# A change to a kernel

A Trainium2 kernel in raw Bass. Each change is traced through the code before it is run; then its result is given, and at the end why.

## The inputs

The reference program's inputs, by name, type and shape:

~~~text
x: float32 [128, 32, 128]
condB_theta: float32 [128]
condB_phi: float32 [128]
itok_B_0_7: int32 [128]
itok_B_0_15: int32 [128]
condB_safetyscore: float32 [128]
L1_cond_Wi: float32 [8, 128, 512]
L1_cond_bi: float32 [8, 512]
L1_cond_Wo: float32 [8, 512, 128]
L1_cond_bo: float32 [8, 128]
L1_cond_gamma: float32 [8, 128]
L1_cond_beta: float32 [8, 128]
L2_cond_down_W: float32 [32, 128]
L2_cond_down_b: float32 [32]
L2_cond_up_W: float32 [128, 32]
L2_cond_up_b: float32 [128]
L2_cond_expert_W: float32 [16, 32, 32]
L2_cond_expert_b: float32 [16, 32]
L2_cond_domain_emb: float32 [16, 32]
L2_cond_ln_gamma: float32 [128]
L2_cond_ln_beta: float32 [128]
L3_cond_U: float32 [128, 32]
L3_cond_V: float32 [128, 32]
L3_cond_safety_bias: float32 [128]
L3_cond_gate_w1: float32 [32, 128]
L3_cond_gate_b1: float32 [32]
L3_cond_gate_w2: float32 [1, 32]
L3_cond_gate_b2: float32 [1]
L3_cond_resp_w: float32 [128, 32]
L3_cond_resp_b: float32 [128]
~~~

## The kernel

This version passes the check below. Parts that the changes do not touch are left out, as marked.

~~~python
import concourse.bass as bass
from concourse import mybir
from contextlib import ExitStack
def cond_seq_program(nc, x, expert1_col, expert1_row, expert2_col, expert2_row, angles, l1_w, l1_vec,
                     dom_w, rows, ln_rows, const_f, tokmask, params, param_at, out):
    f32, bf16, i32 = mybir.dt.float32, mybir.dt.bfloat16, mybir.dt.int32
    ALU, ACT, AX = mybir.AluOpType, mybir.ActivationFunctionType, mybir.AxisListType
    B, S, D = x.shape
    E1 = l1_w.shape[2]
    E3 = 3 * E1
    IC = l1_w.shape[3] // D
    A = param_at["down_wt"][2]
    E2 = dom_w.shape[0]
    R = param_at["gate_w1t"][2]
    Q = 4
    W = (B + E1 * (Q - 1)) // Q
    NSLOT = W * Q
    WP = -(-W // 4) * 4
    NP = 128
    SC = 8
    NX = S // SC
    PS = 3
    NPERM = (S + PS - 1) // PS
    NK = 4
    NY = 4
    GPQ = 4
    NQ = B * S // (NP * GPQ)
    TQ = NP * GPQ
    TWO_PI_HI, TWO_PI_LO = 6.28125, 0.0019353071795864769
    MAGIC = float(3 * 2 ** 22)
    EPS1, EPS2, EPS3 = 1e-12, 1e-5, 1e-8
    KNOB = min(max(1.0, 0.1), 1.0)
# ... lines 33 to 38 left out
    with ctx:
        def sb(name, shape, dt=f32):
            return ctx.enter_context(nc.sbuf_tensor(name, shape, dt))
        def sem(name):
            return ctx.enter_context(nc.semaphore(name))
        cst = sb("cst", [NP, c_n])
        def const(name, p=NP):
            a, b = c_at[name]
            return cst[0:p, a:b]
# ... lines 48 to 51 left out
        def param(name):
            p, a, n = param_at[name]
            return prm[0:p, a:a + n]
        safety, uv_s, uvt_s, bi_s = param("safety"), param("uv"), param("uv_t"), param("l1_bi")
        dwt, db4, ut4 = param("down_wt"), param("down_b4"), param("up_t4")
        dbt, det, lnc = param("dom_b"), param("dom_e"), param("ln_cols")
# ... lines 58 to 61 left out
        bank = sb("bank", [D, 2, E1, IC * D])
# ... lines 63 to 72 left out
        oh1r = sb("oh1r", [E3, B])
        oh2r = sb("oh2r", [E2, B])
        cnt = sb("cnt", [E3, 4])
        start4 = sb("start4", [E3, 1])
# ... lines 77 to 86 left out
        ve, rstd = sb("ve", [NP, 2]), sb("rstd", [NP, 2])
        yg = sb("yg", [NP, D])
        y1 = sb("y1", [NP, NY, D])
        mhalf = sb("mhalf", [NP, GPQ])
        phalf = sb("phalf", [NP, 1])
        Z, Zp, Zs = sb("Z", [2 * A, 2 * A]), sb("Zp", [2 * A, 2 * A]), sb("Zs", [2 * A, 2 * A])
        gsv = sb("gsv", [2 * A, 8])
        dG = sb("dG", [B, A * A])
        dW = sb("dW", [NP, B // Q, Q, A])
        biasT = sb("biasT", [NP, B // Q])
        x1k = xb[:, :, :].rearrange("p s d -> p (s d)").rearrange("p (i n) -> p i n", i=NQ)
        x1T = sb("x1T", [D, 2, TQ])
        hid = sb("hid", [NP, 2, GPQ * S])
        eobd = sb("eobd", [NP, GPQ, Q, S])
        r2 = sb("r2", [NP, 2, TQ])
        bst2, mv2 = sb("bst2", [NP, GPQ, 6]), sb("mv2", [NP, 2, GPQ, 2])
        ln2s = sb("ln2s", [NP, 2, 4, GPQ])
        y2 = sb("y2", [NP, 2, TQ])
        lnr = sb("lnr", [NP, 2, D])
# ... lines 106 to 110 left out
        M = sb("M", [D, D])
        rrow = sb("rrow", [1, 8, D])
        rsp = sb("rsp", [1, 2, 3, D], bf16)
        rb3, ones3 = sb("rb3", [3, 2, D], bf16), sb("ones3", [3, NP], bf16)
        hb2 = sb("hb2", [NP, 1])
        zeros = sb("zeros", [NP, 512])
# ... lines 117 to 122 left out
        oS = sb("oS", [NP, 2, GPQ, D])
        bk = [ctx.enter_context(nc.psum_tensor(f"bank{i}", [128, 512], f32)) for i in range(8)]
        names = """ld_const ld_ids ld_ang ld_mask ld_prm ld_wi ld_wo ld_vec ld_rows ld_ids2 ids_f oh1_done oh1r_done oh2r_done
            cnt_done wcount_a wcount_done start_mm start_done end_done ohw_a ohw_done rank_mm rank_done
            base_mm base_done place_done placed_done pl_mm pl_done ew_mm ew_done row_mm row_done bi_mm bi_done
            ang_a ang_b ang_c ang_d ang_e trig_done nst_done rot_a rot_done perm_mm perm_act perm_dve
            wi_staged mm1_done gelu_done mm2_done oh16_done bo24_done bst_done mv_done ve_done rstd_done yg_done y1_done
            half_done junk_done gram_mm z_done piv_done zs_done gpow_done t0_done gadd_done grec_done t_done
            diag_done dpow_done dadd_done drec_done ts_done post_pe post_cp e2f_a e2f_done e2g_done
            dG_done dwd_done dW_zero dW_done bias_mm bias_done eobd_zero zeros_done xp_done x1T_done down_done hid_done
            eo_mm eobd_done up_done r2_done bst2_done mv2_done ve2_done rstd2_done nmean2_done
            nmr2_done y2_done y2T_done x2T_done pool_done x2k_a x2k_done z_done3 h1_mm h1_done st_mm
            tanh_done sig_done st_done o_done out_done rrow_a rsp_a rsp_b rsp_c rsp_d rsp_done
            rb3_done hb2_done saf_a saf_done""".split()
        s = {n: sem(n) for n in names + [f"ld_x{k}" for k in range(NX)]
             + [f"ld_x1_{k}" for k in range(NQ)] + [f"y1_stored_{k}" for k in range(NY)]}
        def after(eng, name, n):
            if not isinstance(n, int) or n > 0:
                eng.wait_ge(s[name], n)
        def ld(eng, dst, src, name):
            eng.dma_start(dst, src).then_inc(s[name], 16)
        x1_dram = nc.dram_tensor("layer1_out", ((B + NSLOT) * S, D), f32, kind="Internal").ap()
        dw_dram = nc.dram_tensor("dw_by_batch", (B, A * A), f32, kind="Internal").ap()
        block = ctx.enter_context(nc.Block())
        H = [[bk[0], bk[1]], [bk[2], bk[3]]]
        OT = [bk[4], bk[5], bk[6]]
        Z3 = [bk[3], bk[5]]
        def expert_regs(eng, name):
            regs = [[eng.alloc_register(f"{name}{k}{j}") for j in range(4)] for k in range(2)]
            def load(w):
                if w % 4 == 0:
                    eng.load(regs[w // 4 % 2], ew_i[0:1, w:w + 4])
            def at(w):
                return eng.snap(regs[w // 4 % 2][w % 4], min_val=0, max_val=E1 - 1)
            return load, at
        SLOTS = W + 4
        POST = A + 1
        def load_x1(eng, first):
            for k in range(NY):
                eng.wait_ge(s[f"y1_stored_{k}"], 16 * len(range(k, W, NY)))
            for i in range(first, NQ, 2):
                ld(eng, x1k[:, i, :].rearrange("p (g d) -> p g d", g=GPQ),
                   x1_dram[TQ * i:TQ * (i + 1)].rearrange("(g p) d -> p g d", p=NP), f"ld_x1_{i}")
        @block.sync
        def _(sp):
            ld(sp, e1c_i[:, :], expert1_col, "ld_ids")
            ld(sp, ang[:, 0:2], angles, "ld_ang")
            for k in range(NX):
                ld(sp, xb[:, k * SC:(k + 1) * SC, :], x[:, k * SC:(k + 1) * SC, :], f"ld_x{k}")
            ld(sp, prm[:, :], params, "ld_prm")
            ld(sp, bank[:, 0, :, :], l1_w[:, 0], "ld_wi")
            ld(sp, bank[:, 1, :, :], l1_w[:, 1], "ld_wo")
            ld(sp, vec[:, :, :, :], l1_vec.partition_broadcast(NP), "ld_vec")
            ld(sp, e2c_i[:, :], expert2_col, "ld_ids2")
            ld(sp, e2r_i[:, :], expert2_row.partition_broadcast(E2), "ld_ids2")
            sp.wait_ge(s["dG_done"], 16)
            ld(sp, dw_dram, dG[:, :], "dwd_done")
            sp.wait_ge(s["dwd_done"], 16)
            sp.wait_ge(s["dW_zero"], 1)
            for q in range(Q):
                ld(sp, dW[A * q:A * q + A, :, q, :],
                   dw_dram.rearrange("(g q) (a o) -> q a g o", q=Q, a=A)[q], "dW_done")
            sp.wait_ge(s["rsp_done"], 3)
            for k in range(2):
                for j in range(3):
                    ld(sp, rb3[j:j + 1, k, :], rsp[0:1, k, j, :], "rb3_done")
            load_x1(sp, 0)
            for i in range(NQ):
                sp.wait_ge(s["o_done"], i + 1)
                after(sp, "out_done", 16 * i)
                sp.dma_start(out[Q * GPQ * i:Q * GPQ * (i + 1)].rearrange("(g q) s d -> (q s) g d", q=Q),
                             oS[:, i % 2, :, :]).then_inc(s["out_done"], 16)
            sp.wait_ge(s["out_done"], 16 * NQ)
        @block.gpsimd
        def _(pool):
            pool.memset(zeros[:, :], 0.0).then_inc(s["zeros_done"], 1)
            pool.memset(mhalf[:, :], -0.5)
            pool.memset(phalf[:, :], 0.5)
            pool.memset(ones3[:, :], 1.0).then_inc(s["half_done"], 1)
            pool.memset(eobd[:, :, :, :], 0.0).then_inc(s["eobd_zero"], 1)
            pool.memset(dW[:, :, :, :], 0.0).then_inc(s["dW_zero"], 1)
            pool.wait_ge(s["half_done"], 1)
            pool.wait_ge(s["row_done"], 1)
            for w in range(SLOTS + 1):
# ... lines 207 to 211 left out
                if 0 <= v < W:
                    pool.wait_ge(s["y1_done"], v + 1)
                    pool.indirect_dma_start(x1_dram, bass.IndirectOffsetOnAxis(row_i[:, v:v + 1], 0),
                                            y1[:, v % NY, :], None).then_inc(s[f"y1_stored_{v % NY}"], 16)
# ... lines 216 to 223 left out
                if w == 2:
                    pool.wait_ge(s["e2g_done"], 1)
                    pool.indirect_dma_start(dG[:, :], None, dom_w,
                                            bass.IndirectOffsetOnAxis(e2g_i[:, 0:1], 0)).then_inc(s["dG_done"], 16)
                if w == POST - 1:
                    pool.wait_ge(s["diag_done"], 1)
                    pool.tensor_tensor(gsv[:, 6:7], gsv[:, 5:6], phalf[0:2 * A, :], ALU.pow).then_inc(s["dpow_done"], 1)
            g2 = lnr[:, 0, :].rearrange("p (o d) -> p o d", o=1).broadcast_to([NP, GPQ, D])
            b2 = lnr[:, 1, :].rearrange("p (o d) -> p o d", o=1).broadcast_to([NP, GPQ, D])
            pool.wait_ge(s["ld_rows"], 16 * 2)
            for i in range(NQ + 1):
                if i < NQ:
                    p = i % 2
                    pool.wait_ge(s["mv2_done"], i + 1)
                    after(pool, "y2_done", i - 1)
                    pool.tensor_scalar(ln2s[:, p, 0, :], mv2[:, p, :, 1], EPS2, None, ALU.add).then_inc(s["ve2_done"], 1)
                    pool.tensor_scalar(ln2s[:, p, 2, :], mv2[:, p, :, 0], -1.0, None, ALU.mult).then_inc(s["nmean2_done"], 1)
                    pool.wait_ge(s["ve2_done"], i + 1)
# ... lines 242 to 245 left out
                if i >= 1:
# ... lines 247 to 251 left out
                    pool.wait_ge(s["x2k_a"], k + 1)
                    pool.tensor_tensor(v, v, b2, ALU.add).then_inc(s["x2k_done"], 1)
        quad = xr[:, :, :].rearrange("b s (k r) -> b s k r", r=4)
        quad_in = xb[:, :, :].rearrange("b s (k r) -> b s k r", r=4)
        @block.scalar
        def _(act):
# ... lines 258 to 276 left out
            def stage(w):
                act_load(w)
                e = act_expert(w)
                after(act, "mm1_done", 2 * (w - 1))
                act.activation(wi_st[:, w % 2, :], bank[:, 0, bass.ds(e, 1), :].rearrange("p o n -> p (o n)"), ACT.Copy)\
                   .then_inc(s["wi_staged"], 1)
            for k in range(0, NPERM, 2):
# ... lines 284 to 293 left out
                act.activation(xT[:, :, k * PS:k * PS + m, :],
                               bk[k % 4][:, 0:m * NSLOT].rearrange("p (s w q) -> p w s q", s=m, q=Q), ACT.Copy).then_inc(s["perm_act"], 1)
            def copies(n):
                act.wait_ge(s["post_pe"], n)
                for dst, src in (((tt_s[:, :, :].rearrange("k m r -> k (m r)"), bk[7][0:A, 0:2 * A]),),
                                 ((uo_t[:, :], bk[7][0:A, 0:D]), (ur[:, :], bk[7][0:A, D:D + A]),
                                  (vo[:, :], bk[7][:, D + A:D + 2 * A])),
                                 ((vv[:, :], bk[7][0:A, 0:A]), (p1[:, :], bk[7][0:A, A:A + D])),
                                 ((fm[:, :], bk[7][0:A, 0:D]),),
                                 ((M[:, :], bk[7][:, 0:D]),))[n - 1]:
                    last = act.activation(dst, src, ACT.Copy)
                last.then_inc(s["post_cp"], 1)
            act.wait_ge(s["ld_prm"], 16)
            act.wait_ge(s["bi_done"], 1)
            for w in range(SLOTS):
                if POST + 1 < w <= POST + 6:
                    copies(w - POST - 1)
                if w + 1 < W:
                    stage(w + 1)
                if w < W:
                    after(act, "mm2_done", w - 1)
                    for c in range(IC):
                        if c % 2 == 0:
                            act.wait_ge(s["mm1_done"], 2 * w + c // 2 + 1)
                        act.activation(hT[:, w % 2, c * NP:(c + 1) * NP], H[w % 2][c // 2][:, (c % 2) * NP:(c % 2 + 1) * NP],
                                       ACT.Gelu, bias=biW[:, c, w:w + 1]).then_inc(s["gelu_done"], 1)
                if w == POST + 7:
                    act.activation(saf[:, 1, :], safety, ACT.Tanh, scale=0.5).then_inc(s["saf_a"], 1)
            load_x1(act, 1)
            act.wait_ge(s["hb2_done"], 1)
            def gate_h1(k):
                act.wait_ge(s["h1_mm"], k + 1)
                after(act, "st_mm", k - 1)
                act.activation(h1[:, k % 2, :], bk[7][0:R, 0:GPQ * Q], ACT.Relu, bias=gb1[:, :],
                               scale=1.0 / S).then_inc(s["h1_done"], 1)
            def gate_tanh(k):
                act.wait_ge(s["st_mm"], k + 1)
                after(act, "sig_done", k)
                act.activation(stg[:, 0, :], bk[7][:, 64:64 + GPQ], ACT.Tanh, bias=hb2[:, :], scale=0.5)\
                   .then_inc(s["tanh_done"], 1)
            def x1_T(i):
                act.wait_ge(s["xp_done"], i + 1)
                after(act, "down_done", i - 1)
                act.activation(x1T[:, i % 2, :], bk[6][:, :], ACT.Copy).then_inc(s["x1T_done"], 1)
            def hidden(i):
                act.wait_ge(s["down_done"], i + 1)
                after(act, "eo_mm", i - 1)
                act.activation(hid[:, i % 2, :], bk[0][:, 0:GPQ * S], ACT.Gelu, bias=db4[:, :]).then_inc(s["hid_done"], 1)
            x1_T(0)
            hidden(0)
            x1_T(1)
            for i in range(NQ + 4):
                if 0 <= i - 4:
                    gate_tanh(i - 4)
                if i + 1 < NQ:
                    hidden(i + 1)
                if i + 2 < NQ:
                    x1_T(i + 2)
                if 1 <= i <= NQ:
                    k, p = i - 1, (i - 1) % 2
                    act.wait_ge(s["nmr2_done"], k + 1)
                    act.wait_ge(s["r2_done"], k + 1)
                    after(act, "y2T_done", k - 1)
                    after(act, "x2k_a", k - 1)
                    for g in range(GPQ):
                        last = act.activation(y2[:, p, g * D:(g + 1) * D], r2[:, p, g * D:(g + 1) * D], ACT.Identity,
                                              scale=ln2s[:, p, 1, g:g + 1], bias=ln2s[:, p, 3, g:g + 1])
                    last.then_inc(s["y2_done"], 1)
                if 0 <= i - 2 < NQ:
                    k, p = i - 2, i % 2
                    act.wait_ge(s["y2T_done"], k + 1)
                    after(act, "z_done3", k - 1)
                    after(act, "pool_done", k - 1)
                    act.activation(x2T[:, p, :], bk[4][:, :], ACT.Identity, scale=lnc[:, 0:1], bias=lnc[:, 1:2])\
                       .then_inc(s["x2T_done"], 1)
                if 0 <= i - 3 < NQ:
                    gate_h1(i - 3)
        @block.vector
        def _(dve):
            def split3(k, full, rest, parts):
                dve.tensor_copy(parts[:, 0, :], full).then_inc(s["rsp_a"], 1)
                dve.wait_ge(s["rsp_a"], k + 1)
                dve.tensor_tensor(rest[:, 0, :], full, parts[:, 0, :], ALU.subtract).then_inc(s["rsp_b"], 1)
                dve.wait_ge(s["rsp_b"], k + 1)
                dve.tensor_copy(parts[:, 1, :], rest[:, 0, :]).then_inc(s["rsp_c"], 1)
                dve.wait_ge(s["rsp_c"], k + 1)
                dve.tensor_tensor(rest[:, 1, :], rest[:, 0, :], parts[:, 1, :], ALU.subtract).then_inc(s["rsp_d"], 1)
                dve.wait_ge(s["rsp_d"], k + 1)
                dve.tensor_copy(parts[:, 2, :], rest[:, 1, :]).then_inc(s["rsp_done"], 1)
            dve.wait_ge(s["ld_ang"], 16)
            dve.tensor_scalar(ang[:, 2:4], ang[:, 0:2], 1.0 / (TWO_PI_HI + TWO_PI_LO), MAGIC, ALU.mult, ALU.add)\
               .then_inc(s["ang_a"], 1)
            dve.wait_ge(s["ang_a"], 1)
            dve.tensor_scalar(ang[:, 8:10], ang[:, 2:4], -MAGIC, None, ALU.add).then_inc(s["ang_b"], 1)
            dve.wait_ge(s["ang_b"], 1)
            dve.scalar_tensor_tensor(ang[:, 2:4], ang[:, 8:10], -TWO_PI_HI, ang[:, 0:2], ALU.mult, ALU.add)\
# ... lines 390 to 395 left out
            dve.wait_ge(s["ang_d"], 2)
            dve.tensor_scalar(ang[:, 6:8], ang[:, 2:4], float(3.14159265358979 / 2), None, ALU.add).then_inc(s["ang_e"], 1)
            dve.wait_ge(s["ld_ids"], 32)
            dve.tensor_copy(e1c[:, :], e1c_i[:, :])
# ... lines 400 to 409 left out
            dve.wait_ge(s["wcount_a"], 1)
            dve.tensor_scalar(cnt[:, 1:2], cnt[:, 3:4], MAGIC, -MAGIC, ALU.add, ALU.add).then_inc(s["wcount_done"], 1)
            dve.wait_ge(s["rank_mm"], 1)
            dve.tensor_tensor_reduce(out=rank[:, 0:E1], in0=bk[5][:, 0:E1], in1=oh1[:, :], scale=1.0, scalar=0.0,
                                     op0=ALU.mult, op1=ALU.add, accum_out=ang[:, 0:1]).then_inc(s["rank_done"], 1)
            dve.wait_ge(s["start_mm"], 1)
            dve.tensor_copy(cnt[:, 2:3], bk[4][0:E3, 500:501])
            dve.tensor_scalar(start4[:, :], bk[4][0:E3, 500:501], float(Q), None, ALU.mult).then_inc(s["start_done"], 1)
            dve.wait_ge(s["start_done"], 1)
            dve.tensor_tensor(cnt[:, 3:4], cnt[:, 2:3], cnt[:, 1:2], ALU.add).then_inc(s["end_done"], 1)
            dve.wait_ge(s["base_mm"], 1)
            dve.wait_ge(s["rank_done"], 1)
# ... lines 422 to 436 left out
            def perm_copy(k):
                dve.wait_ge(s["perm_mm"], k + 1)
                m = min(PS, S - k * PS)
                dve.tensor_copy(xT[:, :, k * PS:k * PS + m, :],
                                bk[k % 4][:, 0:m * NSLOT].rearrange("p (s w q) -> p w s q", s=m, q=Q)).then_inc(s["perm_dve"], 1)
# ... lines 442 to 454 left out
            for k in range(1, NPERM, 2):
# ... lines 456 to 460 left out
                if k == 5:
                    dve.tensor_copy(oh16[:, :], ohw[:, 0, :]).then_inc(s["oh16_done"], 1)
                    split3(0, param("l1_bo"), bo_rest, bo3)
                    dve.wait_ge(s["rsp_done"], 1)
                    dve.tensor_scalar(bo24[:, 0, :], bo3[:, 0, :], const("third", E3)[:, 0:1], None, ALU.mult)\
                       .then_inc(s["bo24_done"], 1)
                    for k in (1, 2):
                        dve.wait_ge(s["bo24_done"], k)
                        dve.scalar_tensor_tensor(bo24[:, k, :], bo3[:, k, :], const("third", E3)[:, k:k + 1],
                                                 bo24[:, k - 1, :], ALU.mult, ALU.add).then_inc(s["bo24_done"], 1)
                if k == 9:
                    dve.wait_ge(s["row_mm"], 1)
# ... lines 473 to 477 left out
            def of_expert(w, k):
                return vec[:, bass.ds(dve_expert(w), 1), k, :].rearrange("p o d -> p (o d)")
            for w in range(SLOTS):
# ... lines 481 to 490 left out
                if 0 <= u < W:
                    dve.wait_ge(s["rstd_done"], u + 1)
                    dve.scalar_tensor_tensor(y1[:, u % NY, :], yg[:, :], rstd[:, u % 2:u % 2 + 1], of_expert(u, 1),
                                             ALU.mult, ALU.add).then_inc(s["y1_done"], 1)
                if gs:
                    dve.wait_ge(s["zs_done"], j + 1)
# ... lines 497 to 502 left out
                if gs:
                    dve.wait_ge(s["gpow_done"], j + 1)
                    dve.tensor_scalar(gsv[:, 2:3], gsv[:, 0:1], EPS3, None, ALU.add).then_inc(s["gadd_done"], 1)
                if v == 0:
                    dve.wait_ge(s["ld_vec"], 16)
# ... lines 508 to 514 left out
                if 0 <= v < W:
                    dve.tensor_scalar(ve[:, v % 2:v % 2 + 1], mv[:, v % 2, 1:2], EPS1, None, ALU.add)\
                       .then_inc(s["ve_done"], 1)
                if gs:
# ... lines 519 to 521 left out
                    dve.wait_ge(s["t_done"], j + 1)
                    dve.scalar_tensor_tensor(Z[:, :], Zp[:, :], gsv[:, 4:5], Zs[:, :], ALU.mult, ALU.add)\
                       .then_inc(s["z_done"], 1)
                if w == 1:
                    dve.wait_ge(s["ld_ids2"], 32)
                    dve.tensor_copy(e2f[:, :], e2c_i[:, :])
                    dve.tensor_copy(e2r[:, :], e2r_i[:, :]).then_inc(s["e2f_a"], 1)
                    dve.wait_ge(s["e2f_a"], 1)
                    dve.tensor_scalar(e2f[:, :], e2f[:, :], 1.0, 0.0, ALU.add, ALU.max)
                    dve.tensor_scalar(e2r[:, :], e2r[:, :], 1.0, 0.0, ALU.add, ALU.max).then_inc(s["e2f_done"], 1)
                    dve.wait_ge(s["e2f_done"], 1)
                    dve.tensor_scalar(e2g_i[:, :], e2f[:, :], float(E2 - 1), None, ALU.min).then_inc(s["e2g_done"], 1)
                    dve.tensor_scalar(oh2r[:, :], e2r[:, :], float(E2 - 1), const("part", E2), ALU.min, ALU.is_equal)\
                       .then_inc(s["oh2r_done"], 1)
                if w == 3:
                    dve.wait_ge(s["bias_mm"], 1)
                    dve.tensor_copy(biasT[:, :], bk[7][:, 64:64 + B // Q]).then_inc(s["bias_done"], 1)
                if w == POST - 1:
                    dve.wait_ge(s["z_done"], A + 1)
                    dve.tensor_tensor_reduce(out=Zp[:, 0:A], in0=Z[:, 0:A], in1=const("eye32", 2 * A), scale=1.0,
                                             scalar=0.0, op0=ALU.mult, op1=ALU.add, accum_out=gsv[:, 5:6])\
                       .then_inc(s["diag_done"], 1)
                if w == POST:
                    dve.wait_ge(s["dpow_done"], 1)
                    dve.tensor_scalar(gsv[:, 7:8], gsv[:, 6:7], EPS3, None, ALU.add).then_inc(s["dadd_done"], 1)
                    dve.wait_ge(s["dadd_done"], 1)
                    dve.reciprocal(gsv[:, 6:7], gsv[:, 7:8]).then_inc(s["drec_done"], 1)
                    dve.wait_ge(s["drec_done"], 1)
                    dve.tensor_scalar(Zs[:, 0:A], Z[:, A:2 * A], gsv[:, 6:7], None, ALU.mult).then_inc(s["ts_done"], 1)
                if w == POST + 1:
                    dve.wait_ge(s["ld_rows"], 16 * 2)
                    split3(1, rrow[:, 2, :], rrow[:, 3:5, :], rsp[:, 0, :, :])
                if w == POST + 2:
                    dve.tensor_tensor(rrow[:, 5, :], rrow[:, 0, :], rrow[:, 1, :], ALU.add).then_inc(s["rrow_a"], 1)
                    dve.wait_ge(s["rrow_a"], 1)
                    split3(2, rrow[:, 5, :], rrow[:, 6:8, :], rsp[:, 1, :, :])
            dve.tensor_scalar(hb2[:, :], gb2[:, :], 0.5, None, ALU.mult).then_inc(s["hb2_done"], 1)
            dve.wait_ge(s["saf_a"], 1)
            dve.tensor_scalar(saf[:, 0, :], saf[:, 1, :], 0.5 * KNOB, 0.5 * KNOB, ALU.mult, ALU.add).then_inc(s["saf_done"], 1)
            dve.wait_ge(s["saf_done"], 1)
            def pool_sum(k):
                p = k % 2
                dve.wait_ge(s["x2T_done"], k + 1)
                after(dve, "h1_mm", k - 1)
                dve.reduce_sum(pooled[:, p, :], x2T[:, p, :].rearrange("p (b s) -> p b s", s=S), axis=AX.X)\
                   .then_inc(s["pool_done"], 1)
            def finish(k):
                p = k % 2
                dve.wait_ge(s["tanh_done"], k + 1)
                dve.tensor_scalar(stg[:, 1, :], stg[:, 0, :], 0.5, 0.5, ALU.mult, ALU.add).then_inc(s["sig_done"], 1)
                dve.wait_ge(s["sig_done"], k + 1)
                dve.tensor_tensor(stt_[:, p, :], stg[:, 1, :], saf[:, 0, GPQ * k:GPQ * (k + 1)], ALU.mult)\
# ... lines 574 to 576 left out
                dve.wait_ge(s["x2k_done"], k + 1)
                after(dve, "out_done", 16 * (k - 1))
                for g in range(GPQ):
                    last = dve.scalar_tensor_tensor(oS[:, p, g, :], Z3[k % 2][:, g * D:(g + 1) * D], stt_[:, p, g:g + 1],
                                                    x2k[:, k % NK, g * D:(g + 1) * D], ALU.mult, ALU.add)
                last.then_inc(s["o_done"], 1)
            dve.wait_ge(s["eobd_zero"], 1)
            for i in range(NQ + 4):
                if i < NQ:
                    dve.wait_ge(s["eo_mm"], i + 1)
                    after(dve, "up_done", i)
                    for q in range(Q):
                        bb = biasT[A * q:A * q + A, GPQ * i:GPQ * (i + 1)].rearrange("p (g o) -> p g o", o=1)\
                            .broadcast_to([A, GPQ, S])
                        last = dve.tensor_tensor(eobd[A * q:A * q + A, :, q, :],
                                                 bk[1][A * q:A * q + A, 0:GPQ * S].rearrange("p (g s) -> p g s", g=GPQ),
                                                 bb, ALU.add)
                    last.then_inc(s["eobd_done"], 1)
                if 0 <= i - 3 < NQ:
                    pool_sum(i - 3)
                if i >= 4:
                    finish(i - 4)
                if i < NQ:
                    p = i % 2
                    dve.wait_ge(s["up_done"], i + 1)
                    dve.wait_ge(s[f"ld_x1_{i}"], 16)
                    after(dve, "y2_done", i - 1)
                    after(dve, "mv2_done", i)
                    dve.tensor_tensor(r2[:, p, :], bk[2][:, :], x1k[:, i, :], ALU.add).then_inc(s["r2_done"], 1)
                    dve.wait_ge(s["r2_done"], i + 1)
                    for g in range(GPQ):
                        dve.bn_stats(bst2[:, g, :], r2[:, p, g * D:(g + 1) * D]).then_inc(s["bst2_done"], 1)
                    after(dve, "nmean2_done", i - 1)
                    for g in range(GPQ):
                        dve.wait_ge(s["bst2_done"], GPQ * i + g + 1)
# ... lines 612 to 614 left out
        def _(pe):
            mm = pe.matmul
            def keep_warm(n):
                for _ in range(n):
                    mm(bk[2][:, :], zeros[:, 0:NP], zeros[:, :], start=True, stop=True)
            pe.wait_ge(s["zeros_done"], 1)
            keep_warm(3)
            pe.wait_ge(s["oh1_done"], 1)
            mm(bk[5][:, 0:E1], const("before"), oh1[:, :], start=True, stop=True).then_inc(s["rank_mm"], 1)
            pe.wait_ge(s["wcount_done"], 1)
            mm(bk[4][0:E3, 500:501], const("before8", E1), cnt[0:E1, 1:2], start=True, stop=True).then_inc(s["start_mm"], 1)
            pe.wait_ge(s["start_done"], 1)
            mm(bk[6][:, 0:1], oh1r[0:E1, :], start4[0:E1, :], start=True, stop=True).then_inc(s["base_mm"], 1)
            keep_warm(1)
            pe.wait_ge(s["ohw_done"], 1)
            pe.wait_ge(s["rank_done"], 1)
            mm(bk[5][0:1, 0:WP], const("part", E1), ohw[0:E1, 0, :], start=True, stop=True).then_inc(s["ew_mm"], 1)
            keep_warm(1)
            pe.wait_ge(s["place_done"], 1)
# ... lines 634 to 669 left out
            def up_to_tokens(w):
                pe_load(w)
                e = pe_expert(w)
                after(pe, "yg_done", w - 2)
                mm(OT[w % 3][:, 0:NP], oh16[:, w:w + 1].broadcast_to([E3, NP]), bo24[:, 2, :], start=True, stop=False)
                mm(OT[w % 3][:, 0:NP], xT[:, w, :, :].rearrange("p s q -> p (s q)"), ident, start=False, stop=False)
                for c in range(IC):
                    pe.wait_ge(s["gelu_done"], w * IC + c + 1)
                    last = mm(OT[w % 3][:, 0:NP], hT[:, w % 2, c * NP:(c + 1) * NP],
                              bank[:, 1, bass.ds(e, 1), c * D:(c + 1) * D].rearrange("p o d -> p (o d)"),
                              start=False, stop=(c == IC - 1))
                last.then_inc(s["mm2_done"], 1)
            def post(n):
                t7 = bk[7]
                if n == 1:
                    pe.wait_ge(s["ts_done"], 1)
                    last = pe.transpose(t7[0:A, 0:2 * A], Zs[:, 0:A], cst[0:2 * A, 0:2 * A])
                elif n == 2:
                    pe.wait_ge(s["post_cp"], 1)
                    mm(t7[0:A, 0:D], tt_s[:, 0, :], uvt_s[:, 0:D], start=True, stop=True)
                    mm(t7[0:A, D:D + A], uvt_s[:, 0:A], tt_s[:, 0, :], start=True, stop=True)
                    last = mm(t7[:, D + A:D + 2 * A], uvt_s[:, D:2 * D], tt_s[:, 1, :], start=True, stop=True)
                elif n == 3:
                    pe.wait_ge(s["post_cp"], 2)
                    mm(t7[0:A, 0:A], vo[:, :], vo[:, :], start=True, stop=True)
                    last = mm(t7[0:A, A:A + D], ur[:, :], rwt[:, :], start=True, stop=True)
                elif n == 4:
                    pe.wait_ge(s["post_cp"], 3)
                    last = mm(t7[0:A, 0:D], vv[:, :], p1[:, :], start=True, stop=True)
                else:
                    pe.wait_ge(s["post_cp"], 4)
                    last = mm(t7[:, 0:D], uo_t[:, :], fm[:, :], start=True, stop=True)
                last.then_inc(s["post_pe"], 1)
            for w in range(SLOTS):
                if w < W:
                    pe.wait_ge(s["wi_staged"], w + 1)
                    for c in range(IC):
                        if c % 2 == 0:
                            after(pe, "gelu_done", (w - 2) * IC + c + 2)
                        last = mm(H[w % 2][c // 2][:, (c % 2) * NP:(c % 2 + 1) * NP], wi_st[:, w % 2, c * D:(c + 1) * D],
                                  xT[:, w, :, :].rearrange("p s q -> p (s q)"), start=True, stop=True)
                        if c % 2 == 1:
                            last.then_inc(s["mm1_done"], 1)
                if w == 1:
                    pe.wait_ge(s["ld_wo"], 16)
                if 0 <= w - 1 < W:
                    up_to_tokens(w - 1)
                if w == 2:
                    pe.wait_ge(s["oh2r_done"], 1)
                    pe.wait_ge(s["z_done"], 1)
                    for q in range(Q):
                        mm(bk[7][A * q:A * q + A, 64:64 + B // Q], dbt[:, :], oh2r[:, q:B:Q], start=True, stop=False)
                        last = mm(bk[7][A * q:A * q + A, 64:64 + B // Q], det[:, :], oh2r[:, q:B:Q], start=False, stop=True)
                    last.then_inc(s["bias_mm"], 1)
                if POST < w <= POST + 5:
                    post(w - POST)
            def load_T(i):
                pe.wait_ge(s[f"ld_x1_{i}"], 16)
                after(pe, "x1T_done", i)
                for g in range(GPQ):
                    last = pe.transpose(bk[6][:, g * D:(g + 1) * D], x1k[:, i, g * D:(g + 1) * D], ident)
                last.then_inc(s["xp_done"], 1)
            def down(i):
                pe.wait_ge(s["x1T_done"], i + 1)
                after(pe, "hid_done", i)
                v = x1T[:, i % 2, :].rearrange("p (g q s) -> p g q s", g=GPQ, q=Q)
                for q in range(Q):
                    last = mm(bk[0][A * q:A * q + A, 0:GPQ * S], dwt[:, :], v[:, :, q, :], start=True, stop=True)
                last.then_inc(s["down_done"], 1)
            def expert(i):
                pe.wait_ge(s["hid_done"], i + 1)
                after(pe, "eobd_done", i)
                for g in range(GPQ):
                    last = mm(bk[1][:, g * S:(g + 1) * S], dW[:, GPQ * i + g, :, :].rearrange("p q o -> p (q o)"),
                              hid[:, i % 2, g * S:(g + 1) * S], start=True, stop=True)
                last.then_inc(s["eo_mm"], 1)
            def bias(bank_, k):
                mm(bank_[:, :], ones3[:, :], rb3[:, k, :].rearrange("k (o d) -> k o d", o=1).broadcast_to([3, GPQ, D]),
                   start=True, stop=False)
            def up(i):
                after(pe, "r2_done", i)
                bias(bk[2], 0)
                pe.wait_ge(s["eobd_done"], i + 1)
                for g in range(GPQ):
                    last = mm(bk[2][:, g * D:(g + 1) * D], eobd[:, g, :, :].rearrange("p q s -> p (q s)"), ut4[:, :],
                              start=False, stop=(g == GPQ - 1))
                last.then_inc(s["up_done"], 1)
            def back(i):
                pe.wait_ge(s["y2_done"], i + 1)
                after(pe, "x2T_done", i)
                for g in range(GPQ):
                    last = pe.transpose(bk[4][:, g * D:(g + 1) * D], y2[:, i % 2, g * D:(g + 1) * D], ident)
                last.then_inc(s["y2T_done"], 1)
            def response(i):
                if i == 0:
                    pe.wait_ge(s["post_cp"], 5)
                pe.wait_ge(s["pool_done"], i + 1)
                after(pe, "tanh_done", i)
                mm(bk[7][0:R, 0:GPQ * Q], gw1[:, :], pooled[:, i % 2, :], start=True, stop=True).then_inc(s["h1_mm"], 1)
                after(pe, "o_done", i - 1)
                bias(Z3[i % 2], 1)
                for g in range(GPQ):
                    last = mm(Z3[i % 2][:, g * D:(g + 1) * D], x2T[:, i % 2, g * D:(g + 1) * D], M[:, :], start=False,
                              stop=(g == GPQ - 1))
                last.then_inc(s["z_done3"], 1)
            def strength(i):
                pe.wait_ge(s["h1_done"], i + 1)
                for q in range(Q):
                    last = mm(bk[7][S * q:S * q + S, 64:64 + GPQ], gw2[:, 0:1].broadcast_to([R, S]),
                              h1[:, i % 2, q:GPQ * Q:Q], start=True, stop=True)
                last.then_inc(s["st_mm"], 1)
            pe.wait_ge(s["rb3_done"], 16 * 6)
            pe.wait_ge(s["y1_done"], W)
            keep_warm(5)
            pe.wait_ge(s["dW_done"], 16 * Q)
            load_T(0)
            down(0)
            load_T(1)
            for i in range(NQ + 4):
                if i < NQ:
                    expert(i)
                if 0 <= i - 4:
                    strength(i - 4)
                if i + 1 < NQ:
                    down(i + 1)
                if i + 2 < NQ:
                    load_T(i + 2)
                if i < NQ:
                    up(i)
                if 0 <= i - 2 < NQ:
                    back(i - 2)
                if 0 <= i - 3 < NQ:
                    response(i - 3)
def kernel(**inputs):
# ... lines 804 to 809 left out
    B, S, D = a["x"].shape
    E1, E2 = a["L1_cond_Wi"].shape[0], a["L2_cond_expert_W"].shape[0]
    A = a["L2_cond_down_W"].shape[0]
    Q = 4
    W = (B + E1 * (Q - 1)) // Q
    NSLOT = W * Q
    p = np.arange(128)
    lastrow = np.where((p[:, None] % A) <= A - 2 - np.arange(A)[None], -1.0, 0.0)
    WP = -(-W // 4) * 4
    tokmask = np.concatenate([-S * (p[None] % Q == q) for q in range(Q)], axis=1).astype(f)
    rowbase = S * (B + Q * np.arange(W)[None] + p[:, None] % Q) + p[:, None] // Q
    const = np.concatenate([
        np.eye(128), (p[:, None] < p[None, :]), np.tile(np.arange(NSLOT), (128, 1)), np.tile(np.arange(E1), (128, 1)),
        p[:, None], lastrow, np.eye(A)[p % A], (p[:, None] < np.arange(3 * E1)[None] % E1),
        p[:, None] % E1, p[:, None] // E1 == np.arange(3)[None],
        np.tile(np.arange(WP), (128, 1)), B - p[:, None], rowbase, np.ones((128, 1))],
# ... lines 826 to 833 left out
    parts = {
        "uv": np.concatenate([a["L3_cond_U"], a["L3_cond_V"]], axis=1),
        "uv_t": np.concatenate([a["L3_cond_U"].T, a["L3_cond_V"].T], axis=1),
        "l1_bi": a["L1_cond_bi"], "l1_bo": np.tile(a["L1_cond_bo"], (3, 1)),
        "down_wt": a["L2_cond_down_W"].T, "down_b4": np.tile(a["L2_cond_down_b"], Q).reshape(Q * A, 1),
        "up_t4": np.tile(a["L2_cond_up_W"].T, (Q, 1)),
# ... lines 840 to 843 left out
        "gate_w2": a["L3_cond_gate_w2"].reshape(-1, 1), "gate_b2": np.tile(a["L3_cond_gate_b2"].reshape(1, 1), (128, 1)),
# ... lines 845 to 865 left out
    for name, v in ins.items():
        v = np.ascontiguousarray(v)
        arrays[f"in_{name}"] = v
        args[name] = nc.dram_tensor(f"in_{name}", v.shape, mybir.dt.from_np(v.dtype), kind="ExternalInput").ap()
    out = nc.dram_tensor("out_0", (B, S, D), mybir.dt.float32, kind="ExternalOutput").ap()
# ... lines 871 to 874 left out
~~~

## The check

Each version is built for the chip and then run in the instruction-level simulator with its race detector on. The run must end, and the outputs must be finite and agree with the reference within bounds. A version can fail by a data race, a semaphore race, a deadlock, NaN or inf, wrong values, a read of memory that it has not written, or a refusal by the build. The simulator fills memory that was never written with NaN and refuses most reads of bytes that still belong to an earlier tile.

## Change 1, to the kernel above

~~~diff
--- before.py
+++ after.py
@@ -93,7 +93,9 @@
         gsv = sb("gsv", [2 * A, 8])
         dG = sb("dG", [B, A * A])
         dW = sb("dW", [NP, B // Q, Q, A])
-        biasT = sb("biasT", [NP, B // Q])
+        brow, brest = sb("brow", [B // Q, NP]), sb("brest", [B // Q, 2, NP])
+        bparts = sb("bparts", [B // Q, 3, NP], bf16)
+        brow3 = sb("brow3", [3, B // Q, NP], bf16)
         x1k = xb[:, :, :].rearrange("p s d -> p (s d)").rearrange("p (i n) -> p i n", i=NQ)
         x1T = sb("x1T", [D, 2, TQ])
         hid = sb("hid", [NP, 2, GPQ * S])
@@ -129,7 +131,7 @@
             wi_staged mm1_done gelu_done mm2_done oh16_done bo24_done bst_done mv_done ve_done rstd_done yg_done y1_done
             half_done junk_done gram_mm z_done piv_done zs_done gpow_done t0_done gadd_done grec_done t_done
             diag_done dpow_done dadd_done drec_done ts_done post_pe post_cp e2f_a e2f_done e2g_done
-            dG_done dwd_done dW_zero dW_done bias_mm bias_done eobd_zero zeros_done xp_done x1T_done down_done hid_done
+            dG_done dwd_done dW_zero dW_done bias_mm bias_done bpd_done brow3_done eobd_act eobd_zero zeros_done xp_done x1T_done down_done hid_done
             eo_mm eobd_done up_done r2_done bst2_done mv2_done ve2_done rstd2_done nmean2_done
             nmr2_done y2_done y2T_done x2T_done pool_done x2k_a x2k_done z_done3 h1_mm h1_done st_mm
             tanh_done sig_done st_done o_done out_done rrow_a rsp_a rsp_b rsp_c rsp_d rsp_done
@@ -143,10 +145,14 @@
             eng.dma_start(dst, src).then_inc(s[name], 16)
         x1_dram = nc.dram_tensor("layer1_out", ((B + NSLOT) * S, D), f32, kind="Internal").ap()
         dw_dram = nc.dram_tensor("dw_by_batch", (B, A * A), f32, kind="Internal").ap()
+        bp_dram = nc.dram_tensor("domain_bias_parts", (B // Q, 3, NP), bf16, kind="Internal").ap()
         block = ctx.enter_context(nc.Block())
         H = [[bk[0], bk[1]], [bk[2], bk[3]]]
         OT = [bk[4], bk[5], bk[6]]
         Z3 = [bk[3], bk[5]]
+        ACT_Q = 3
+        def blocks(q):
+            return bk[1][A * q:A * q + A, 0:GPQ * S].rearrange("p (g s) -> p g s", g=GPQ)
         def expert_regs(eng, name):
             regs = [[eng.alloc_register(f"{name}{k}{j}") for j in range(4)] for k in range(2)]
             def load(w):
@@ -157,10 +163,11 @@
             return load, at
         SLOTS = W + 4
         POST = A + 1
-        def load_x1(eng, first):
+        def all_y1_stored(eng):
             for k in range(NY):
                 eng.wait_ge(s[f"y1_stored_{k}"], 16 * len(range(k, W, NY)))
-            for i in range(first, NQ, 2):
+        def load_x1(eng, quads):
+            for i in quads:
                 ld(eng, x1k[:, i, :].rearrange("p (g d) -> p g d", g=GPQ),
                    x1_dram[TQ * i:TQ * (i + 1)].rearrange("(g p) d -> p g d", p=NP), f"ld_x1_{i}")
         @block.sync
@@ -182,11 +189,17 @@
             for q in range(Q):
                 ld(sp, dW[A * q:A * q + A, :, q, :],
                    dw_dram.rearrange("(g q) (a o) -> q a g o", q=Q, a=A)[q], "dW_done")
-            sp.wait_ge(s["rsp_done"], 3)
+            sp.wait_ge(s["rsp_done"], 2)
+            ld(sp, bp_dram, bparts[:, :, :], "bpd_done")
+            sp.wait_ge(s["bpd_done"], 16)
+            ld(sp, brow3[:, :, :], bp_dram.rearrange("g k n -> k g n"), "brow3_done")
+            all_y1_stored(sp)
+            load_x1(sp, range(1, 2))
+            sp.wait_ge(s["rsp_done"], 4)
             for k in range(2):
                 for j in range(3):
                     ld(sp, rb3[j:j + 1, k, :], rsp[0:1, k, j, :], "rb3_done")
-            load_x1(sp, 0)
+            load_x1(sp, range(2, NQ))
             for i in range(NQ):
                 sp.wait_ge(s["o_done"], i + 1)
                 after(sp, "out_done", 16 * i)
@@ -319,8 +332,10 @@
                                        ACT.Gelu, bias=biW[:, c, w:w + 1]).then_inc(s["gelu_done"], 1)
                 if w == POST + 7:
                     act.activation(saf[:, 1, :], safety, ACT.Tanh, scale=0.5).then_inc(s["saf_a"], 1)
-            load_x1(act, 1)
+            all_y1_stored(act)
+            load_x1(act, range(1))
             act.wait_ge(s["hb2_done"], 1)
+            act.wait_ge(s["eobd_zero"], 1)
             def gate_h1(k):
                 act.wait_ge(s["h1_mm"], k + 1)
                 after(act, "st_mm", k - 1)
@@ -331,6 +346,12 @@
                 after(act, "sig_done", k)
                 act.activation(stg[:, 0, :], bk[7][:, 64:64 + GPQ], ACT.Tanh, bias=hb2[:, :], scale=0.5)\
                    .then_inc(s["tanh_done"], 1)
+            def spread(i):
+                act.wait_ge(s["eo_mm"], i + 1)
+                after(act, "up_done", i)
+                for q in range(ACT_Q):
+                    last = act.activation(eobd[A * q:A * q + A, :, q, :], blocks(q), ACT.Copy)
+                last.then_inc(s["eobd_act"], 1)
             def x1_T(i):
                 act.wait_ge(s["xp_done"], i + 1)
                 after(act, "down_done", i - 1)
@@ -343,6 +364,8 @@
             hidden(0)
             x1_T(1)
             for i in range(NQ + 4):
+                if i < NQ:
+                    spread(i)
                 if 0 <= i - 4:
                     gate_tanh(i - 4)
                 if i + 1 < NQ:
@@ -533,9 +556,9 @@
                     dve.tensor_scalar(e2g_i[:, :], e2f[:, :], float(E2 - 1), None, ALU.min).then_inc(s["e2g_done"], 1)
                     dve.tensor_scalar(oh2r[:, :], e2r[:, :], float(E2 - 1), const("part", E2), ALU.min, ALU.is_equal)\
                        .then_inc(s["oh2r_done"], 1)
-                if w == 3:
+                if w == A:
                     dve.wait_ge(s["bias_mm"], 1)
-                    dve.tensor_copy(biasT[:, :], bk[7][:, 64:64 + B // Q]).then_inc(s["bias_done"], 1)
+                    dve.tensor_copy(brow[:, :], bk[7][0:B // Q, 64:64 + NP]).then_inc(s["bias_done"], 1)
                 if w == POST - 1:
                     dve.wait_ge(s["z_done"], A + 1)
                     dve.tensor_tensor_reduce(out=Zp[:, 0:A], in0=Z[:, 0:A], in1=const("eye32", 2 * A), scale=1.0,
@@ -548,13 +571,13 @@
                     dve.reciprocal(gsv[:, 6:7], gsv[:, 7:8]).then_inc(s["drec_done"], 1)
                     dve.wait_ge(s["drec_done"], 1)
                     dve.tensor_scalar(Zs[:, 0:A], Z[:, A:2 * A], gsv[:, 6:7], None, ALU.mult).then_inc(s["ts_done"], 1)
-                if w == POST + 1:
-                    dve.wait_ge(s["ld_rows"], 16 * 2)
-                    split3(1, rrow[:, 2, :], rrow[:, 3:5, :], rsp[:, 0, :, :])
-                if w == POST + 2:
-                    dve.tensor_tensor(rrow[:, 5, :], rrow[:, 0, :], rrow[:, 1, :], ALU.add).then_inc(s["rrow_a"], 1)
-                    dve.wait_ge(s["rrow_a"], 1)
-                    split3(2, rrow[:, 5, :], rrow[:, 6:8, :], rsp[:, 1, :, :])
+            dve.wait_ge(s["bias_done"], 1)
+            split3(1, brow[:, :], brest, bparts)
+            dve.wait_ge(s["ld_rows"], 16 * 2)
+            split3(2, rrow[:, 2, :], rrow[:, 3:5, :], rsp[:, 0, :, :])
+            dve.tensor_tensor(rrow[:, 5, :], rrow[:, 0, :], rrow[:, 1, :], ALU.add).then_inc(s["rrow_a"], 1)
+            dve.wait_ge(s["rrow_a"], 1)
+            split3(3, rrow[:, 5, :], rrow[:, 6:8, :], rsp[:, 1, :, :])
             dve.tensor_scalar(hb2[:, :], gb2[:, :], 0.5, None, ALU.mult).then_inc(s["hb2_done"], 1)
             dve.wait_ge(s["saf_a"], 1)
             dve.tensor_scalar(saf[:, 0, :], saf[:, 1, :], 0.5 * KNOB, 0.5 * KNOB, ALU.mult, ALU.add).then_inc(s["saf_done"], 1)
@@ -585,12 +608,8 @@
                 if i < NQ:
                     dve.wait_ge(s["eo_mm"], i + 1)
                     after(dve, "up_done", i)
-                    for q in range(Q):
-                        bb = biasT[A * q:A * q + A, GPQ * i:GPQ * (i + 1)].rearrange("p (g o) -> p g o", o=1)\
-                            .broadcast_to([A, GPQ, S])
-                        last = dve.tensor_tensor(eobd[A * q:A * q + A, :, q, :],
-                                                 bk[1][A * q:A * q + A, 0:GPQ * S].rearrange("p (g s) -> p g s", g=GPQ),
-                                                 bb, ALU.add)
+                    for q in range(ACT_Q, Q):
+                        last = dve.tensor_copy(eobd[A * q:A * q + A, :, q, :], blocks(q))
                     last.then_inc(s["eobd_done"], 1)
                 if 0 <= i - 3 < NQ:
                     pool_sum(i - 3)
@@ -718,8 +737,9 @@
                     pe.wait_ge(s["oh2r_done"], 1)
                     pe.wait_ge(s["z_done"], 1)
                     for q in range(Q):
-                        mm(bk[7][A * q:A * q + A, 64:64 + B // Q], dbt[:, :], oh2r[:, q:B:Q], start=True, stop=False)
-                        last = mm(bk[7][A * q:A * q + A, 64:64 + B // Q], det[:, :], oh2r[:, q:B:Q], start=False, stop=True)
+                        cols = slice(64 + A * q, 64 + A * q + A)
+                        mm(bk[7][0:B // Q, cols], oh2r[:, q:B:Q], dbt[:, :], start=True, stop=False)
+                        last = mm(bk[7][0:B // Q, cols], oh2r[:, q:B:Q], det[:, :], start=False, stop=True)
                     last.then_inc(s["bias_mm"], 1)
                 if POST < w <= POST + 5:
                     post(w - POST)
@@ -737,19 +757,27 @@
                     last = mm(bk[0][A * q:A * q + A, 0:GPQ * S], dwt[:, :], v[:, :, q, :], start=True, stop=True)
                 last.then_inc(s["down_done"], 1)
             def expert(i):
+                if i == 0:
+                    pe.wait_ge(s["dW_done"], 16 * Q)
+                    pe.wait_ge(s["brow3_done"], 16)
                 pe.wait_ge(s["hid_done"], i + 1)
                 after(pe, "eobd_done", i)
+                after(pe, "eobd_act", i)
                 for g in range(GPQ):
+                    mm(bk[1][:, g * S:(g + 1) * S], brow3[:, GPQ * i + g, :], ones3[:, 0:S], start=True, stop=False)
                     last = mm(bk[1][:, g * S:(g + 1) * S], dW[:, GPQ * i + g, :, :].rearrange("p q o -> p (q o)"),
-                              hid[:, i % 2, g * S:(g + 1) * S], start=True, stop=True)
+                              hid[:, i % 2, g * S:(g + 1) * S], start=False, stop=True)
                 last.then_inc(s["eo_mm"], 1)
             def bias(bank_, k):
                 mm(bank_[:, :], ones3[:, :], rb3[:, k, :].rearrange("k (o d) -> k o d", o=1).broadcast_to([3, GPQ, D]),
                    start=True, stop=False)
             def up(i):
+                if i == 0:
+                    pe.wait_ge(s["rb3_done"], 16 * 6)
                 after(pe, "r2_done", i)
                 bias(bk[2], 0)
                 pe.wait_ge(s["eobd_done"], i + 1)
+                pe.wait_ge(s["eobd_act"], i + 1)
                 for g in range(GPQ):
                     last = mm(bk[2][:, g * D:(g + 1) * D], eobd[:, g, :, :].rearrange("p q s -> p (q s)"), ut4[:, :],
                               start=False, stop=(g == GPQ - 1))
@@ -778,10 +806,7 @@
                     last = mm(bk[7][S * q:S * q + S, 64:64 + GPQ], gw2[:, 0:1].broadcast_to([R, S]),
                               h1[:, i % 2, q:GPQ * Q:Q], start=True, stop=True)
                 last.then_inc(s["st_mm"], 1)
-            pe.wait_ge(s["rb3_done"], 16 * 6)
-            pe.wait_ge(s["y1_done"], W)
-            keep_warm(5)
-            pe.wait_ge(s["dW_done"], 16 * Q)
+            keep_warm(8)
             load_T(0)
             down(0)
             load_T(1)
~~~

### Trace

Step 1. The hunks, in order.
- Buffers: `biasT` goes. `brow`, `brest` (f32), `bparts` and `brow3` (bf16) arrive.
- Semaphores: `bpd_done`, `brow3_done` and `eobd_act` are added.
- DRAM and helpers: `bp_dram`, `ACT_Q = 3`, and `blocks(q)`, a view of `bk[1]`.
- `load_x1` is split into `all_y1_stored` and a load over a given range.
- sync: waits `rsp_done` 2, stores `bparts`, reloads it as `brow3`, loads quad 1, waits `rsp_done` 4, loads `rb3`, then quads 2 and up.
- scalar: loads quad 0, waits `eobd_zero`, and gains `spread(i)` at the head of each trip.
- vector: the bias copy moves from w==3 to w==A and reads `bk[7][0:B//Q, 64:192]`. The split3 calls move behind the slot loop as k=1,2,3. The eobd work shrinks to q=3.
- tensor: the bias matmuls swap operands. `expert` adds a bias matmul. The waits on `rb3_done`, `y1_done` and `dW_done` move or vanish, and keep_warm becomes 8.

Step 2. Sizes. `Q*A` fills 128 partitions, so A=32. `eobd` in `up` gives Q*S=128, so S=32. TQ=512, and with D=128 the view `x1k` needs S*D=4096=NQ*512. That gives NQ=8, B=128, B//Q=32, POST=33. Then `brow` is [32,128], `brow3` is [3,32,128] and `bp_dram` is (32,3,128). New SBUF per partition is 512+1024+768+8192 bytes less 128, about 10 KiB. The full total cannot be formed because some buffers are not printed. The printed large ones (bank about 32 KiB at E1=8, xT 19, xb 16, dW 16, the rest mostly 4 to 8 each) leave tens of KiB.

Step 3. Bias matmul. `mm(bk[7][0:B // Q, cols], oh2r[:, q:B:Q], dbt[:, :], start=True...)` has lhsT [E2,32], rhs [E2,32], out [32,32]. Row g, column A*q+a is the bias of batch 4g+q. Does the start of q=1 spoil q=0? The Trainium skill (PSUM) says a start clears bits over bank × quadrant and leaves data. Each q closes its second matmul before the next start, so finished columns stay. The four q cover columns 64..191, exactly `64:64 + NP`.

Step 4. Do the results survive in bk[7] from w=2 until vector slot 32? The printed tensor slot loop touches bk[7] only in `bias` at w==2 and in `post` for w from 34. `post(1)` waits `ts_done`, issued on vector at w==33, after the w==32 copy in the same in-order queue. `post(2)`, the first to reach columns 64 and up, waits `post_cp` 1, which is later still. The earlier gram data is protected by `pe.wait_ge(s["z_done"], 1)`. Columns 96..191 are newly overwritten; earlier bk[7] users lie in lines left out. The bias inputs read by gelu are in `biW` after `bi_done`, and by w=2 the tensor queue has waited for slot-1 gelus.

Step 5. split3 numbering. Call 0 at k==5 reaches 1 on all five semaphores. Call 1 waits `rsp_a` 2, `rsp_b` 2 and so on, and ends with `rsp_done` 2. Calls 2 and 3 end at 3 and 4. sync waits 2 before storing `bparts` and 4 before reading `rsp`. Both thresholds match. `dve.wait_ge(s["bias_done"], 1)` stands between the PSUM copy and the read of `brow`. `brest[:, 0, :]` indexes the tensor directly, as split3 needs.

Step 6. DRAM round trip. The store raises `bpd_done` to 16 and sync waits 16 before the reload. A DMA that reads what an earlier DMA wrote is not ordered after it by the same queue, so that wait is needed and present. The source "k g n" matches [3,32,128] with runs of 128 bf16. `expert(0)` waits `brow3_done` 16.

Step 7. `expert`. lhsT `brow3[:, GPQ * i + g, :]` is [3,128] and rhs `ones3[:, 0:S]` is [3,32], so out is [128,32]: partition A*q+a gets bias[4i+g][A*q+a], the value formerly in `biasT`. The first matmul starts and sets bits over the same 128 × 32 area; the second, `start=False`, adds there. The next g clears bits only after its predecessor is complete. At i=7, g=3 the index is 31, in range. Three bf16 parts carry about fp32 precision. Mixing bf16 and fp32 matmuls in one group is legal in kind: both accumulate in FP32. Is `ones3` ordered? Pool waits `half_done` before the y1 stores, and tensor waits `ld_x1_0`, which follows those stores.

Step 8. bk[1] is read by scalar (partitions 0..95) and vector (96..127) at once. The Trainium skill (PSUM) states that accesses in different 32-partition quadrants of one bank do not collide. The `eobd` writes are disjoint partitions too. Overwrite of bk[1] by `expert(i)` waits both `eobd_done` i and `eobd_act` i. `up(i)` waits both at i+1. Overwrite of `eobd` waits `up_done` i on both engines. Scalar's first write follows `eobd_zero`, so the memset cannot land on top.

Step 9. Removed `y1_done` wait. keep_warm(8) writes bk[2], which is H[1][0]. Its last readers are gelus. `up_to_tokens(W-1)` waits `gelu_done` up to W*IC, so they are finished. `load_T(0)` writes bk[6], an OT bank: it waits `ld_x1_0`, issued after `all_y1_stored(act)`, whose stores follow every `y1_done`. `down(0)` and `expert(0)` write H banks, also free. The loads overwrite `xb` only after all stores, hence after the permutations. Quads 2..7 on sync also follow `all_y1_stored(sp)`.

Step 10. Start-up cycle? load_T(1) needs sync's quad 1, which needs `rsp_done` 2 and all stores, and vector reaches split3(1) without the late phases. Scalar waits `hb2_done`, which vector issues after split3(3), needing only `ld_rows`. `saf_a` is raised in scalar's slot loop. `up(0)` waits `rb3_done` 96, fed by sync after `rsp_done` 4. No arrow returns.

Step 11. Steady cycle, trip i. Scalar `spread(i)` needs tensor `expert(i)` and `up(i-1)`. `up(i-1)` needs `spread(i-1)`, at the head of scalar's previous trip. Tensor trip i-1 ends with `back(i-3)`, needing `y2_done` i-2 from scalar trip i-2, and `response(i-4)`, needing `tanh_done` i-4 from scalar trip i-1 behind `spread(i-1)` only; `strength(i-5)` comes before it. `pool_done` i-3 needs x2T of quad i-4, made in scalar trip i-2. For i=0, `hidden(0)` and `x1_T(1)` precede `spread(0)`. At i=7 spread ends; trips 8..11 are as before. Could `down(i+1)` starve? It needs `x1T_done` i+2, from `x1_T(i+1)` in scalar trip i-1. It moves.

Step 12. Moved waits: `rb3` is first read in `up(0)` and `dW` in `expert(0)`, both behind their waits. Part of `finish` is left out, but the change leaves it alone.

Step 13. Weighing: no fault appears. The riskiest new access is the concurrent scalar and vector reading of bk[1] with its reuse, closed by `after(pe, "eobd_act", i)` together with the quadrant split. The remaining doubt is unseen bk[7] use and the SBUF total. The forecast is that the version passes.

Verdict before the run: it passes the check (chance of passing: 87 in 100).

### Result

The version passed the check.

## Why change 1 passed

A near version failed with a data race:

~~~text
PsumBankConflict: PSUM bank conflict (core 0): DVE READ(bank7) and the earlier Activation READ(bank7) both use PSUM bank 7, partitions 0-31, and nothing orders them: the earlier instruction is Activation instruction #221 and engine DVE is only synchronized with Activation instructions through #219.
Prior Instruction I-1264 : ACT Activation wait:S[post_pe]>=5 out=[dt.float32@M_set:[[128, 128], [1, 128]]] in=[dt.float32@bank7_set:[[512, 128], [1, 128]], 0, 1, 0] func=ActivationFunctionType.Copy  update:S[post_cp]++1
[cut]
~~~

From that version to this one (the hunks that bear on the fault; 4 others are left out):

~~~diff
--- before.py
+++ after.py
@@ -552,4 +557,7 @@
                     dve.tensor_scalar(oh2r[:, :], e2r[:, :], float(E2 - 1), const("part", E2), ALU.min, ALU.is_equal)\
                        .then_inc(s["oh2r_done"], 1)
+                if w == A:
+                    dve.wait_ge(s["bias_mm"], 1)
+                    dve.tensor_copy(brow[:, :], bk[7][0:B // Q, 64:64 + NP]).then_inc(s["bias_done"], 1)
                 if w == POST - 1:
                     dve.wait_ge(s["z_done"], A + 1)
@@ -564,6 +572,4 @@
                     dve.wait_ge(s["drec_done"], 1)
                     dve.tensor_scalar(Zs[:, 0:A], Z[:, A:2 * A], gsv[:, 6:7], None, ALU.mult).then_inc(s["ts_done"], 1)
-            dve.wait_ge(s["bias_mm"], 1)
-            dve.tensor_copy(brow[:, :], bk[7][0:B // Q, 64:64 + NP]).then_inc(s["bias_done"], 1)
             dve.wait_ge(s["bias_done"], 1)
             split3(1, brow[:, :], brest, bparts)
~~~

The place where this could most easily break is bank 7. The bias matmuls at `w == 2` leave `bk[7][0:B // Q, 64:64 + NP]` to be read much later, while `post` and `copies` reuse partitions 0-31 of that bank.

The line that keeps it right is `if w == A:` with `dve.tensor_copy(brow[:, :], bk[7][0:B // Q, 64:64 + NP])`. With A = 32 and POST = 33, the copy sits in vector slot 32. `ts_done` comes in slot 33 on the same queue, through `dve.tensor_scalar(Zs[:, 0:A], ...)`. Tensor's `post(1)` waits for `ts_done`, and every scalar copy of bank 7 in `copies` waits for `post_pe`. Hence the bias read precedes both the overwrite and those scalar reads.

The near version had the copy after the slot loop. Its message pairs a DVE read with the Activation read waiting `S[post_pe]>=5`, which is the copy to `M`, and vector was synchronized with scalar only through #219, not #221.

The deciding rule comes from the message and from the PSUM page: two engines on one bank and quadrant must be ordered, reads against reads included. In the near version `post(2)` could likely also have overwritten columns 64 to 191 before the copy; no message shows that.

The trace in hindsight. The forecast was right. Step 4 decided it: the copy at slot 32 precedes `ts_done`, which gates `post(1)`. It argued about overwriting and did not name the scalar reads of bank 7, but the same chain through `post_pe` orders them.

Step 10 is false in "needing only ld_rows": on the vector queue `hb2_done` also stands behind `dve.wait_ge(s["bias_done"], 1)` and the `rsp` and `rrow_a` waits. No cycle follows.

Step 4 on gram data and earlier bank 7 use, and Step 2 on the SBUF total, rested partly on left-out lines. The result settles both open doubts for the check: the build found space and no bank 7 conflict was reported. Nothing here was run on a chip.

To carry over. When a PSUM read is moved later in an engine's queue, check that it still precedes the signal that lets other engines write or even read the same bank and quadrant.
